# A change to a kernel

A Trainium2 kernel in raw Bass. Each change is traced through the code before it is run; then its result is given, and at the end why.

## The kernel

This version passes the check below.

~~~python
from contextlib import ExitStack
import concourse.bass as bass
from concourse import mybir
F32 = mybir.dt.float32
F32R = mybir.dt.float32r
I32 = mybir.dt.int32
ALU = mybir.AluOpType
ACT = mybir.ActivationFunctionType
P = 128
QUAD = 32
QUADS = P // QUAD
BLOCKS = 2
SMALL = 6
SLOTS_PER_BANK = 4
WARM_UP = 11
T_BANKS = 2
PICK_CHUNKS = 8
DVE_CHUNKS = 6
MAX_PICKED = 9
def dlrm_tower(nc, dense, ids, pick_ids, pick_tables, tables, w_pairs, w_dense, b1, w2, b2, w3, out):
    B, D = dense.shape
    NG = len(tables)
    NP, V, _ = pick_tables.shape
    NP -= 1
    PV = V // PICK_CHUNKS
    SLOTS = 1 + NG
    NF = SLOTS + NP
    ND = (NF - 1) // 2
    KP, KC, H1 = w_pairs.shape
    FC = NF // KC
    NW = FC + ND - 1
    H2 = w2.shape[1]
    N1, N2 = H1 // P, H2 // P
    NH = N1 // 2
    TILES = B // P
    NQ = -(-SLOTS // SLOTS_PER_BANK)
    RUN = P // QUADS // BLOCKS
    assert D == P and B == 512 and NF % 2 == 1 and NF <= QUAD and KP == FC * ND and RUN * QUAD == 512
    assert V % PICK_CHUNKS == 0 and PV <= P and NP % 2 == 1 and NP >= 5
    assert TILES == 4 and NQ == 5 and N1 % 2 == 0 and N2 == 2
    gram_dram = [[nc.dram_tensor(f"gram_dram{i}_{c}", (FC, NW, P), F32, kind="Internal").ap() for c in range(KC)]
                 for i in range(2)]
    with ExitStack() as ctx:
        def sb(name, shape, dt=F32):
            return ctx.enter_context(nc.sbuf_tensor(name, shape, dt))
        def psum(name, shape):
            return ctx.enter_context(nc.psum_tensor(name, shape, F32))
        def sem(name):
            return ctx.enter_context(nc.semaphore(name))
        table = [sb(f"table{i}", [PV, PICK_CHUNKS, D]) for i in range(2)]
        table_hi = [sb(f"table_hi{i}", [PV, PICK_CHUNKS, D], F32R) for i in range(2)]
        table_lo = [sb(f"table_lo{i}", [PV, PICK_CHUNKS, D], F32R) for i in range(2)]
        wanted = sb("wanted", [PV, NP + 1, B], I32)
        row_number = sb("row_number", [PV, PICK_CHUNKS])
        distance = sb("distance", [PV, PICK_CHUNKS - DVE_CHUNKS, B])
        row_negated = sb("row_negated", [PV, PICK_CHUNKS])
        onehot = [sb(f"onehot{i}", [PV, PICK_CHUNKS, B], F32R) for i in range(2)]
        picked_t = sb("picked_t", [P, NP, B])
        shared_t = sb("shared_t", [P, B // 2])
        ids_sb = sb("ids_sb", [P, TILES, NG], I32)
        rows = [sb(f"rows{i}", [P, SLOTS, D]) for i in range(2)]
        identity = sb("identity", [P, P])
        feat_t = [sb(f"feat_t{i}", [P, P, QUAD]) for i in range(2)]
        dense_t = sb("dense_t", [P, TILES, P])
        gram = [sb(f"gram{i}", [NF, NF, P]) for i in range(2)]
        pairs = [sb(f"pairs{i}", [KP, KC, P]) for i in range(2)]
        w_pairs_sb = sb("w_pairs_sb", [KP, KC, H1])
        w_dense_sb = sb("w_dense_sb", [P, 2, H1])
        w_dense_sum = sb("w_dense_sum", [P, H1])
        w2_sb = sb("w2_sb", [P, N1, H2])
        w3_sb = sb("w3_sb", [P, N2])
        b1_sb = sb("b1_sb", [P, N1])
        b2_sb = sb("b2_sb", [P, N2])
        h1 = [sb(f"h1_{i}", [P, N1, P]) for i in range(2)]
        h2 = [sb(f"h2_{i}", [P, N2, P]) for i in range(2)]
        y_all = sb("y_all", [1, B])
        transposed_ps = [psum(f"transposed_ps{i}", [P, SLOTS_PER_BANK, P]) for i in range(T_BANKS)]
        last_gram_ps = transposed_ps[0][:].rearrange("p n s -> p (n s)")
        gram_ps = [psum(f"gram_ps{k}", [P, 512]) for k in range(BLOCKS)]
        h1_ps = [psum(f"h1_ps{i}", [P, B]) for i in range(2)]
        h2_ps = [psum(f"h2_ps{i}", [P, 2, P]) for i in range(2)]
        picked_ps = h1_ps
        table_loaded = [sem(f"table_loaded{i}") for i in range(2)]
        first_wanted_loaded = [sem(f"first_wanted_loaded{k}") for k in range(2)]
        wanted_loaded = sem("wanted_loaded")
        row_number_made = sem("row_number_made")
        hi_made = sem("hi_made")
        lo_made = sem("lo_made")
        onehot_made_dve = sem("onehot_made_dve")
        row_negated_made = sem("row_negated_made")
        distance_made = sem("distance_made")
        onehot_made_act = sem("onehot_made_act")
        picked = sem("picked")
        picked_copied = sem("picked_copied")
        picked_placed = sem("picked_placed")
        ids_loaded = sem("ids_loaded")
        dense_loaded = [sem(f"dense_loaded{i}") for i in range(2)]
        weights_loaded = sem("weights_loaded")
        identity_zeroed = sem("identity_zeroed")
        identity_made = sem("identity_made")
        gathered = [[sem(f"gathered{i}_{f}") for f in range(NG)] for i in range(2)]
        transposed = sem("transposed")
        evacuated = sem("evacuated")
        pads_zeroed = sem("pads_zeroed")
        weights_summed = sem("weights_summed")
        dense_t_made = sem("dense_t_made")
        gram_done = sem("gram_done")
        gram_copied_act = sem("gram_copied_act")
        gram_copied_dve = sem("gram_copied_dve")
        gram_written = [[sem(f"gram_written{i}_{c}") for c in range(KC)] for i in range(2)]
        pairs_read = [[sem(f"pairs_read{i}_{c}") for c in range(KC)] for i in range(2)]
        layer1_done = [sem(f"layer1_done{half}") for half in range(2)]
        layer2_done = [sem(f"layer2_done{half}") for half in range(2)]
        layer3_done = sem("layer3_done")
        h1_made_act = sem("h1_made_act")
        h1_made_dve = sem("h1_made_dve")
        h2_made_act = sem("h2_made_act")
        h2_made_dve = sem("h2_made_dve")
        y_made = sem("y_made")
        out_written = sem("out_written")
        def wait_after_first(engine, semaphore, count):
            if not isinstance(count, int) or count > 0:
                engine.wait_ge(semaphore, count)
        def gathered_slots(t):
            return SLOTS if t < TILES // 2 else SLOTS - 1
        def quartet(t, q):
            return list(range(SLOTS_PER_BANK * q, min(SLOTS_PER_BANK * (q + 1), gathered_slots(t))))
        def picked_samples(kk, i):
            return slice(B // 2 if isinstance(kk, int) and 2 * kk + i == NP else 0, B)
        def placings(t):
            return t + 2 + max(0, t - TILES // 2 + 1)
        def wait_wanted(engine, kk, i):
            if isinstance(kk, int) and kk == 0:
                engine.wait_ge(first_wanted_loaded[i], 16)
            elif i == 0:
                engine.wait_ge(wanted_loaded, 16 * kk)
        def dve_chunks(kk, i):
            return PICK_CHUNKS if isinstance(kk, int) and kk == 0 and i == 0 else DVE_CHUNKS
        def onehots_of_dve(kk, i, c):
            k = 2 * kk + i
            return c + 1 if isinstance(k, int) and k == 0 else DVE_CHUNKS * k + (PICK_CHUNKS - DVE_CHUNKS) + c + 1
        def blocks(t):
            if t < TILES - 1:
                return [(gram_ps[k], RUN * k, RUN) for k in range(BLOCKS)]
            return [(gram_ps[0], 0, RUN), (gram_ps[1], RUN, RUN - SMALL), (last_gram_ps, QUAD - SMALL, SMALL)]
        def gram_copy(t, k, j):
            bank, first, count = blocks(t)[k]
            source = bank[QUAD * j:QUAD * j + NF, 0:QUAD * count].rearrange("f (r g) -> f g r", g=QUAD)[:, 0:NF, :]
            return gram[t % 2][:, :, QUAD * j + first:QUAD * j + first + count], source
        block = ctx.enter_context(nc.Block())
        N_WEIGHT_DMAS = 6
        @block.sync
        def _(sp):
            def load_table(kk, i):
                k = 2 * kk + i
                wait_after_first(sp, lo_made, k - 1)
                sp.dma_start(table[i][:], pick_tables[bass.ds(k, 1), :, :].rearrange(
                    "o (p c) d -> p (o c) d", c=PICK_CHUNKS)).then_inc(table_loaded[i], 16)
            def load_first_wanted(k):
                sp.dma_start(wanted[:, k, :], pick_ids[k:k + 1, :].to_broadcast([PV, B])).then_inc(first_wanted_loaded[k], 16)
            def load_wanted(kk):
                wait_after_first(sp, wanted_loaded, 16 * (kk - 1))
                sp.dma_start(wanted[:, bass.ds(2 * kk, 2), :], pick_ids[bass.ds(2 * kk, 2), :].unsqueeze(0).to_broadcast(
                    [PV, 2, B])).then_inc(wanted_loaded, 16)
            def load_dense(t):
                if t > 1:
                    sp.wait_ge(transposed, NQ * (t - 2) + 1)
                sp.dma_start(rows[t % 2][:, 0, :], dense[t * P:(t + 1) * P, :]).then_inc(dense_loaded[t % 2], 16)
            def write_gram(t, c):
                i, rows_f, first = t % 2, slice(FC * c, FC * (c + 1)), FC * c + 1
                end = min(first + NW, NF)
                sp.dma_start(gram_dram[i][c][:, 0:end - first, :], gram[i][rows_f, first:end, :]).then_inc(gram_written[i][c], 16)
                if first + NW > NF:
                    sp.dma_start(gram_dram[i][c][:, NF - first:, :], gram[i][rows_f, 0:first + NW - NF, :]).then_inc(
                        gram_written[i][c], 16)
            sp.dma_start(ids_sb[:], ids.rearrange("(t p) f -> p t f", p=P)).then_inc(ids_loaded, 16)
            load_first_wanted(0)
            load_table(0, 0)
            load_table(0, 1)
            load_first_wanted(1)
            load_dense(0)
            load_wanted(1)
            load_dense(1)
            with sp.Fori(1, NP // 2 - 1) as kk:
                load_table(kk, 0)
                load_table(kk, 1)
                load_wanted(kk + 1)
            load_table(NP // 2 - 1, 0)
            load_table(NP // 2 - 1, 1)
            load_wanted(NP // 2)
            load_table(NP // 2, 0)
            load_table(NP // 2, 1)
            sp.dma_start(w_pairs_sb[:], w_pairs).then_inc(weights_loaded, 16)
            sp.dma_start(w_dense_sb[:], w_dense).then_inc(weights_loaded, 16)
            sp.dma_start(w2_sb[:], w2.rearrange("(c p) n -> p c n", p=P)).then_inc(weights_loaded, 16)
            sp.dma_start(w3_sb[:], w3).then_inc(weights_loaded, 16)
            sp.dma_start(b1_sb[:], b1).then_inc(weights_loaded, 16)
            sp.dma_start(b2_sb[:], b2).then_inc(weights_loaded, 16)
            for t in range(TILES):
                i = t % 2
                if t + 2 < TILES:
                    load_dense(t + 2)
                sp.wait_ge(gram_copied_act, BLOCKS * t + len(blocks(t)))
                sp.wait_ge(gram_copied_dve, BLOCKS * t + len(blocks(t)))
                for c in range(KC):
                    write_gram(t, c)
                for c in range(KC):
                    sp.wait_ge(gram_written[i][c], (16 if c == 0 else 32) * (t // 2 + 1))
                    src = bass.AP(tensor=gram_dram[i][c].tensor, offset=gram_dram[i][c].offset,
                                  ap=[[(NW + 1) * P, FC], [P, ND], [1, P]])
                    sp.dma_start(pairs[i][:, c, :], src).then_inc(pairs_read[i][c], 16)
            sp.wait_ge(y_made, TILES)
            sp.dma_start(out, y_all[:]).then_inc(out_written, 16)
            sp.wait_ge(out_written, 16)
        @block.gpsimd
        def _(pool):
            pool.iota(row_number[:], [[1, PICK_CHUNKS]], base=0, channel_multiplier=PICK_CHUNKS,
                      allow_small_or_imprecise_dtypes=True).then_inc(row_number_made, 1)
            pool.memset(identity[:], 0.0).then_inc(identity_zeroed, 1)
            pool.wait_ge(identity_zeroed, 1)
            pool.affine_select(out=identity[:], in_=identity[:], compare_op=ALU.not_equal, fill=1.0, base=0,
                               pattern=[[-1, P]], channel_multiplier=1).then_inc(identity_made, 1)
            pool.wait_ge(ids_loaded, 16)
            for t in range(TILES):
                for f in range(gathered_slots(t) - 1):
                    q = (f + 1) // SLOTS_PER_BANK
                    if t > 1 and (f == 0 or (f + 1) % SLOTS_PER_BANK == 0):
                        pool.wait_ge(transposed, NQ * (t - 2) + q + 1)
                    pool.indirect_dma_start(
                        rows[t % 2][:, f + 1, :], None, tables[f],
                        bass.IndirectOffsetOnAxis(ap=ids_sb[:, t, f:f + 1], axis=0)).then_inc(gathered[t % 2][f], 16)
        @block.tensor
        def _(pe):
            def pick_chunks(kk, i, part, chunks):
                samples = picked_samples(kk, i)
                for c in chunks:
                    last = nc.tensor.matmul(picked_ps[i][:, samples], part[i][:, c, :], onehot[i][:, c, samples],
                                            start=part is table_hi and c == 0,
                                            stop=part is table_lo and c == PICK_CHUNKS - 1)
                return last
            def pick_begin(kk, i):
                k = 2 * kk + i
                wait_after_first(pe, picked_copied, k - 1)
                pe.wait_ge(hi_made, k + 1)
                for c in range(dve_chunks(kk, i)):
                    pe.wait_ge(onehot_made_dve, onehots_of_dve(kk, i, c))
                    pick_chunks(kk, i, table_hi, [c])
            def pick_end(kk, i):
                k = 2 * kk + i
                pe.wait_ge(lo_made, k + 1)
                n = dve_chunks(kk, i)
                last = pick_chunks(kk, i, table_lo, range(n))
                if n < PICK_CHUNKS:
                    pe.wait_ge(onehot_made_act, k)
                    pick_chunks(kk, i, table_hi, range(n, PICK_CHUNKS))
                    last = pick_chunks(kk, i, table_lo, range(n, PICK_CHUNKS))
                last.then_inc(picked, 1)
            def transpose_quartet(t, q):
                m = NQ * t + q
                if m >= T_BANKS:
                    pe.wait_ge(evacuated, m - T_BANKS + 1)
                for n, slot in enumerate(quartet(t, q)):
                    if slot == 0:
                        pe.wait_ge(dense_loaded[t % 2], 16 * (t // 2 + 1))
                    else:
                        pe.wait_ge(gathered[t % 2][slot - 1], 16 * (t // 2 + 1))
                    last = nc.tensor.transpose(transposed_ps[m % T_BANKS][:, n, :], rows[t % 2][:, slot, :], identity[:])
                last.then_inc(transposed, 1)
            def gram_products(t, k):
                if k == 0:
                    pe.wait_ge(evacuated, NQ * (t + 1))
                    pe.wait_ge(picked_placed, placings(t))
                bank, first, count = blocks(t)[k]
                if t > 0 and k < BLOCKS:
                    pe.wait_ge(gram_copied_act, BLOCKS * (t - 1) + k + 1)
                    pe.wait_ge(gram_copied_dve, BLOCKS * (t - 1) + k + 1)
                for r in range(count):
                    for j in range(QUADS):
                        sample = QUAD * j + first + r
                        last = nc.tensor.matmul(
                            bank[QUAD * j:QUAD * (j + 1), r * QUAD:(r + 1) * QUAD],
                            feat_t[t % 2][:, sample, :], feat_t[t % 2][:, sample, :],
                            start=True, stop=True, tile_position=(0, QUAD * j))
                last.then_inc(gram_done, 1)
            def layer1_dense(t):
                if t > 0:
                    pe.wait_ge(h1_made_act, NH * t)
                    pe.wait_ge(h1_made_dve, NH * t)
                pe.wait_ge(dense_t_made, t + 1)
                for n in range(N1):
                    half, m = divmod(n, NH)
                    nc.tensor.matmul(h1_ps[half][:, m * P:(m + 1) * P], w_dense_sum[:, n * P:(n + 1) * P],
                                     dense_t[:, t, :], start=m == 0, stop=False, skip_group_check=True)
            def layer1_pairs(t, chunks=range(KC)):
                for c in chunks:
                    pe.wait_ge(pairs_read[t % 2][c], 16 * (t // 2 + 1))
                    for n in range(N1):
                        half, m = divmod(n, NH)
                        last = nc.tensor.matmul(h1_ps[half][:, m * P:(m + 1) * P], w_pairs_sb[:, c, n * P:(n + 1) * P],
                                                pairs[t % 2][:, c, :], start=False, stop=c == KC - 1, skip_group_check=True)
                        if c == KC - 1 and m == NH - 1:
                            last.then_inc(layer1_done[half], 1)
            def layer2_half(t, m):
                if t > 0:
                    pe.wait_ge(h2_made_dve if m else y_made, t)
                for n in range(N1):
                    if m == 0:
                        half, mm = divmod(n, NH)
                        pe.wait_ge(h1_made_dve if half else h1_made_act, NH * t + mm + 1)
                    last = nc.tensor.matmul(h2_ps[m][:, 0, :], w2_sb[:, n, m * P:(m + 1) * P], h1[t % 2][:, n, :],
                                            start=n == 0, stop=n == N1 - 1)
                last.then_inc(layer2_done[m], 1)
            def layer3(t):
                for m in range(N2):
                    pe.wait_ge(h2_made_dve if m else h2_made_act, t + 1)
                    last = nc.tensor.matmul(h2_ps[0][0:1, 1, :], w3_sb[:, m:m + 1], h2[t % 2][:, m, :],
                                            start=m == 0, stop=m == N2 - 1)
                last.then_inc(layer3_done, 1)
            pe.wait_ge(identity_made, 1)
            for _ in range(WARM_UP):
                nc.tensor.matmul(gram_ps[0][:, 0:P], identity[:], identity[:], start=True, stop=True)
            for i in range(2):
                pick_begin(0, i)
                pick_end(0, i)
            transpose_quartet(0, 0)
            transpose_quartet(0, 1)
            with pe.Fori(1, NP // 2) as kk:
                for i in range(2):
                    pick_begin(kk, i)
                    pick_end(kk, i)
            transpose_quartet(0, 2)
            transpose_quartet(0, 3)
            for i in range(2):
                pick_begin(NP // 2, i)
                pick_end(NP // 2, i)
            transpose_quartet(0, 4)
            transpose_quartet(1, 0)
            transpose_quartet(1, 1)
            pe.wait_ge(pads_zeroed, 2)
            gram_products(0, 0)
            transpose_quartet(1, 2)
            transpose_quartet(1, 3)
            gram_products(0, 1)
            transpose_quartet(1, 4)
            transpose_quartet(2, 0)
            gram_products(1, 0)
            transpose_quartet(2, 1)
            transpose_quartet(2, 2)
            gram_products(1, 1)
            transpose_quartet(2, 3)
            pe.wait_ge(weights_loaded, 16 * N_WEIGHT_DMAS)
            pe.wait_ge(weights_summed, 1)
            layer1_dense(0)
            layer1_pairs(0)
            transpose_quartet(2, 4)
            layer2_half(0, 0)
            layer2_half(0, 1)
            gram_products(2, 0)
            layer3(0)
            transpose_quartet(3, 0)
            transpose_quartet(3, 1)
            gram_products(2, 1)
            layer1_dense(1)
            layer1_pairs(1)
            transpose_quartet(3, 2)
            layer2_half(1, 0)
            layer2_half(1, 1)
            layer1_dense(2)
            layer3(1)
            transpose_quartet(3, 3)
            transpose_quartet(3, 4)
            layer1_pairs(2, [0])
            for k in range(len(blocks(3))):
                gram_products(3, k)
            layer1_pairs(2, range(1, KC))
            layer2_half(2, 0)
            layer2_half(2, 1)
            layer1_dense(3)
            layer3(2)
            layer1_pairs(3)
            layer2_half(3, 0)
            layer2_half(3, 1)
            layer3(3)
        @block.vector
        def _(dve):
            def prepare_pick(kk, i):
                k = 2 * kk + i
                wait_after_first(dve, picked, k - 1)
                wait_wanted(dve, kk, i)
                samples = picked_samples(kk, i)
                for c in range(dve_chunks(kk, i)):
                    dve.tensor_scalar(onehot[i][:, c, samples], wanted[:, bass.ds(k, 1), samples], row_number[:, c:c + 1], None,
                                      ALU.is_equal).then_inc(onehot_made_dve, 1)
                dve.wait_ge(hi_made, k + 1)
                dve.tensor_tensor(table_lo[i][:], table[i][:], table_hi[i][:].bitcast(F32), ALU.subtract).then_inc(lo_made, 1)
            def place_picked(t, first, end):
                dve.tensor_copy(feat_t[t % 2][:, :, SLOTS + first:SLOTS + end].rearrange("d s f -> d f s"),
                                picked_t[:, first:end, t * P:(t + 1) * P]).then_inc(picked_placed, 1)
            def place_shared(t):
                first = (t - TILES // 2) * P
                dve.tensor_copy(feat_t[t % 2][:, :, SLOTS - 1], shared_t[:, first:first + P]).then_inc(picked_placed, 1)
            def free_features(t):
                dve.wait_ge(gram_done, BLOCKS * (t - 1))
                dve.wait_ge(dense_t_made, t - 1)
            def copy_dense(t):
                dve.wait_ge(evacuated, NQ * t + 1)
                dve.tensor_copy(dense_t[:, t, :], feat_t[t % 2][:, :, 0]).then_inc(dense_t_made, 1)
            def evacuate(t, q):
                m, slots = NQ * t + q, quartet(t, q)
                dve.wait_ge(transposed, m + 1)
                dve.tensor_copy(feat_t[t % 2][:, :, slots[0]:slots[-1] + 1].rearrange("d s f -> d f s"),
                                transposed_ps[m % T_BANKS][:, 0:len(slots), :]).then_inc(evacuated, 1)
            def copy_gram(t, k):
                dve.wait_ge(gram_done, BLOCKS * t + k + 1)
                for j in range(QUADS // 2, QUADS):
                    last = dve.tensor_copy(*gram_copy(t, k, j))
                last.then_inc(gram_copied_dve, 1)
            def relu1(t):
                dve.wait_ge(layer1_done[1], t + 1)
                for n in range(NH, N1):
                    dve.tensor_scalar(h1[t % 2][:, n, :], h1_ps[1][:, (n - NH) * P:(n - NH + 1) * P],
                                      b1_sb[:, n:n + 1], 0.0, ALU.add, ALU.max).then_inc(h1_made_dve, 1)
            def relu2(t):
                dve.wait_ge(layer2_done[1], t + 1)
                dve.tensor_scalar(h2[t % 2][:, 1, :], h2_ps[1][:, 0, :], b2_sb[:, 1:2], 0.0,
                                  ALU.add, ALU.max).then_inc(h2_made_dve, 1)
            for i in range(2):
                dve.memset(feat_t[i][:, :, NF:QUAD], 0.0).then_inc(pads_zeroed, 1)
            dve.wait_ge(row_number_made, 1)
            prepare_pick(0, 0)
            prepare_pick(0, 1)
            with dve.Fori(1, NP // 2) as kk:
                prepare_pick(kk, 0)
                prepare_pick(kk, 1)
            evacuate(0, 0)
            evacuate(0, 1)
            copy_dense(0)
            prepare_pick(NP // 2, 0)
            prepare_pick(NP // 2, 1)
            evacuate(0, 2)
            evacuate(0, 3)
            dve.wait_ge(picked_copied, NP - 1)
            place_picked(0, 0, NP - 1)
            evacuate(0, 4)
            dve.wait_ge(picked_copied, NP)
            place_picked(0, NP - 1, NP)
            evacuate(1, 0)
            evacuate(1, 1)
            place_picked(1, 0, NP)
            dve.wait_ge(weights_loaded, 16 * N_WEIGHT_DMAS)
            dve.tensor_tensor(w_dense_sum[:], w_dense_sb[:, 0, :], w_dense_sb[:, 1, :], ALU.add).then_inc(weights_summed, 1)
            copy_gram(0, 0)
            evacuate(1, 2)
            evacuate(1, 3)
            copy_gram(0, 1)
            evacuate(1, 4)
            copy_dense(1)
            free_features(2)
            evacuate(2, 0)
            place_picked(2, 0, NP)
            dve.wait_ge(picked_copied, NP + 1)
            place_shared(2)
            copy_gram(1, 0)
            evacuate(2, 1)
            evacuate(2, 2)
            copy_gram(1, 1)
            evacuate(2, 3)
            relu1(0)
            evacuate(2, 4)
            copy_dense(2)
            relu2(0)
            free_features(3)
            place_picked(3, 0, NP)
            place_shared(3)
            copy_gram(2, 0)
            evacuate(3, 0)
            evacuate(3, 1)
            copy_gram(2, 1)
            relu1(1)
            evacuate(3, 2)
            relu2(1)
            evacuate(3, 3)
            evacuate(3, 4)
            copy_dense(3)
            for k in range(len(blocks(3))):
                copy_gram(3, k)
            relu1(2)
            relu2(2)
            relu1(3)
            relu2(3)
        @block.scalar
        def _(act):
            def high_part(kk, i):
                act.wait_ge(table_loaded[i], 16 * (kk + 1))
                nc.scalar.copy(table_hi[i][:], table[i][:]).then_inc(hi_made, 1)
            def make_onehot(kk, i):
                k = 2 * kk + i
                wait_after_first(act, onehot_made_act, k - 1)
                wait_wanted(act, kk, i)
                samples = picked_samples(kk, i)
                for c in range(DVE_CHUNKS, PICK_CHUNKS):
                    last = nc.scalar.activation(distance[:, c - DVE_CHUNKS, samples], wanted[:, bass.ds(k, 1), samples], ACT.Abs,
                                                bias=row_negated[:, c:c + 1])
                last.then_inc(distance_made, 1)
                act.wait_ge(distance_made, k)
                nc.scalar.activation(onehot[i][:, DVE_CHUNKS:, samples], distance[:, :, samples], ACT.Relu, bias=1.0,
                                     scale=-1.0).then_inc(onehot_made_act, 1)
            def copy_picked(k, i):
                act.wait_ge(picked, k + 1)
                nc.scalar.copy(picked_t[:, bass.ds(k, 1), :], picked_ps[i][:]).then_inc(picked_copied, 1)
            def copy_gram(t, k):
                act.wait_ge(gram_done, BLOCKS * t + k + 1)
                for j in range(QUADS // 2):
                    last = nc.scalar.copy(*gram_copy(t, k, j))
                last.then_inc(gram_copied_act, 1)
            def relu1(t):
                act.wait_ge(layer1_done[0], t + 1)
                for n in range(NH):
                    nc.scalar.activation(h1[t % 2][:, n, :], h1_ps[0][:, n * P:(n + 1) * P], ACT.Relu,
                                         bias=b1_sb[:, n:n + 1]).then_inc(h1_made_act, 1)
            def relu2(t):
                act.wait_ge(layer2_done[0], t + 1)
                nc.scalar.activation(h2[t % 2][:, 0, :], h2_ps[0][:, 0, :], ACT.Relu, bias=b2_sb[:, 0:1]).then_inc(h2_made_act, 1)
            def copy_y(t):
                act.wait_ge(layer3_done, t + 1)
                nc.scalar.copy(y_all[:, t * P:(t + 1) * P], h2_ps[0][0:1, 1, :]).then_inc(y_made, 1)
            act.wait_ge(row_number_made, 1)
            nc.scalar.activation(row_negated[:], row_number[:], ACT.Copy,
                                 scale=-1.0).then_inc(row_negated_made, 1)
            act.wait_ge(row_negated_made, 1)
            high_part(0, 0)
            high_part(0, 1)
            make_onehot(0, 1)
            with act.Fori(0, NP // 2 - 1) as kk:
                for i in range(2):
                    copy_picked(2 * kk + i, i)
                    high_part(kk + 1, i)
                    make_onehot(kk + 1, i)
            copy_picked(NP - 3, 0)
            high_part(NP // 2, 0)
            make_onehot(NP // 2, 0)
            copy_picked(NP - 2, 1)
            high_part(NP // 2, 1)
            make_onehot(NP // 2, 1)
            copy_picked(NP - 1, 0)
            act.wait_ge(picked, NP + 1)
            nc.scalar.copy(shared_t[:], picked_ps[1][:, picked_samples(NP // 2, 1)]).then_inc(picked_copied, 1)
            act.wait_ge(weights_loaded, 16 * N_WEIGHT_DMAS)
            for t in range(2):
                for k in range(BLOCKS):
                    copy_gram(t, k)
            relu1(0)
            relu2(0)
            copy_gram(2, 0)
            copy_y(0)
            copy_gram(2, 1)
            relu1(1)
            relu2(1)
            copy_y(1)
            for k in range(len(blocks(3))):
                copy_gram(3, k)
            relu1(2)
            relu2(2)
            copy_y(2)
            relu1(3)
            relu2(3)
            copy_y(3)
def kernel(**inputs):
    import numpy as np
    import concourse.bacc as bacc
    from concourse.bass_utils import run_bass_kernel_spmd
    ids = np.asarray(inputs["ids"])
    dense = np.ascontiguousarray(inputs["r_dense_features"])
    B, NS = ids.shape
    D = dense.shape[1]
    NF = NS + 1
    ND = (NF - 1) // 2
    KC = 3
    tables = [np.asarray(inputs[f"tbl_{n}"]) for n in range(NS)]
    small = [n for n in range(NS) if tables[n].shape[0] == 1000]
    picked, shared = small[:MAX_PICKED], small[MAX_PICKED]
    gathered = [n for n in range(NS) if n not in picked and n != shared] + [shared]
    feature = np.array([0] + [n + 1 for n in gathered + picked])
    first, second = np.triu_indices(NF, k=1)
    row_of = np.zeros((NF, NF), np.int64)
    row_of[first, second] = row_of[second, first] = D + np.arange(len(first))
    f = np.arange(NF)[:, None]
    order = row_of[feature[f], feature[(f + 1 + np.arange(ND)[None, :]) % NF]].reshape(KC, -1)
    w1 = np.asarray(inputs["W_top1"])
    arrays = {
        "dense": dense,
        "ids": np.ascontiguousarray(ids[:, gathered]),
        "pick_ids": np.ascontiguousarray(ids[:, picked + [shared]].T),
        "pick_tables": np.stack([tables[n] for n in picked + [shared]]),
        "w_pairs": np.ascontiguousarray(w1[order].transpose(1, 0, 2)),
        "w_dense": np.ascontiguousarray(np.stack([w1[:D], w1[D + len(first):]], axis=1)),
        "b1": np.ascontiguousarray(np.asarray(inputs["b_top1"]).reshape(-1, P).T),
        "w2": np.ascontiguousarray(inputs["W_top2"]),
        "b2": np.ascontiguousarray(np.asarray(inputs["b_top2"]).reshape(-1, P).T),
        "w3": np.ascontiguousarray(np.asarray(inputs["W_top3"]).reshape(-1, P).T),
    }
    for n in gathered:
        arrays[f"tbl_{n}"] = np.ascontiguousarray(tables[n])
    nc = bacc.Bacc("TRN2", target_bir_lowering=False, num_devices=1)
    ap = {n: nc.dram_tensor(n, a.shape, mybir.dt.from_np(a.dtype), kind="ExternalInput").ap()
          for n, a in arrays.items()}
    out = nc.dram_tensor("out", (1, B), F32, kind="ExternalOutput").ap()
    dlrm_tower(nc, ap["dense"], ap["ids"], ap["pick_ids"], ap["pick_tables"], [ap[f"tbl_{n}"] for n in gathered],
               ap["w_pairs"], ap["w_dense"], ap["b1"], ap["w2"], ap["b2"], ap["w3"], out)
    result = run_bass_kernel_spmd(nc, [arrays], core_ids=[0])
    return result.results[0]["out"].reshape(B, 1)
~~~

## The check

Each version is built for the chip and then run in the instruction-level simulator with its race detector on. The run must end, and the outputs must be finite and agree with the reference within bounds. A version can fail by a data race, a semaphore race, a deadlock, NaN or inf, wrong values, a read of memory that it has not written, or a refusal by the build. The simulator fills memory that was never written with NaN and refuses most reads of bytes that still belong to an earlier tile.

## Change 1, to the kernel above

~~~diff
--- before.py
+++ after.py
@@ -291,8 +291,8 @@
                     half, m = divmod(n, NH)
                     nc.tensor.matmul(h1_ps[half][:, m * P:(m + 1) * P], w_dense_sum[:, n * P:(n + 1) * P],
                                      dense_t[:, t, :], start=m == 0, stop=False, skip_group_check=True)
-            def layer1_pairs(t, chunks=range(KC)):
-                for c in chunks:
+            def layer1_pairs(t):
+                for c in range(KC):
                     pe.wait_ge(pairs_read[t % 2][c], 16 * (t // 2 + 1))
                     for n in range(N1):
                         half, m = divmod(n, NH)
@@ -343,14 +343,14 @@
             gram_products(0, 1)
             transpose_quartet(1, 4)
             transpose_quartet(2, 0)
+            pe.wait_ge(weights_loaded, 16 * N_WEIGHT_DMAS)
+            pe.wait_ge(weights_summed, 1)
+            layer1_dense(0)
             gram_products(1, 0)
             transpose_quartet(2, 1)
             transpose_quartet(2, 2)
             gram_products(1, 1)
             transpose_quartet(2, 3)
-            pe.wait_ge(weights_loaded, 16 * N_WEIGHT_DMAS)
-            pe.wait_ge(weights_summed, 1)
-            layer1_dense(0)
             layer1_pairs(0)
             transpose_quartet(2, 4)
             layer2_half(0, 0)
@@ -365,14 +365,13 @@
             transpose_quartet(3, 2)
             layer2_half(1, 0)
             layer2_half(1, 1)
-            layer1_dense(2)
-            layer3(1)
             transpose_quartet(3, 3)
             transpose_quartet(3, 4)
-            layer1_pairs(2, [0])
+            layer1_dense(2)
             for k in range(len(blocks(3))):
                 gram_products(3, k)
-            layer1_pairs(2, range(1, KC))
+            layer3(1)
+            layer1_pairs(2)
             layer2_half(2, 0)
             layer2_half(2, 1)
             layer1_dense(3)
@@ -556,9 +555,9 @@
             copy_gram(2, 1)
             relu1(1)
             relu2(1)
-            copy_y(1)
             for k in range(len(blocks(3))):
                 copy_gram(3, k)
+            copy_y(1)
             relu1(2)
             relu2(2)
             copy_y(2)
~~~

### Trace

1. The diff, in order.
 - `layer1_pairs` loses its `chunks` argument and always runs all `KC` chunks.
 - `pe.wait_ge(weights_loaded, ...)`, `pe.wait_ge(weights_summed, 1)` and `layer1_dense(0)` move from after `transpose_quartet(2, 3)` to before `gram_products(1, 0)`. Touched: `h1_ps[0]`, `h1_ps[1]`, `w_dense_sum`, `dense_t`.
 - `layer1_dense(2)` moves behind `transpose_quartet(3, 4)`; `layer3(1)` moves behind the three `gram_products(3, k)`; `layer1_pairs(2, [0])` merges into the later call.
 - On ScalarE, `copy_y(1)` moves behind `copy_gram(3, k)`. Touched: `h2_ps[0]`, `y_all`, `y_made`.

2. `layer1_pairs` now covers c = 0, 1, 2. The split calls for t=2 covered [0] then [1, 2], so the matmul set is the same, and `layer1_done` still rises once per half at c = 2.

3. Are the operands of the early `layer1_dense(0)` ready? `w_dense_sum` is covered by `weights_summed`. That increment on VectorE follows `evacuate(1, 1)` and `place_picked(1, 0, NP)`, both fed by transposes already issued. `dense_t_made` >= 1 comes from `copy_dense(0)`, earlier still. No cycle arises, and the inputs are written.

4. Is the destination free? `picked_ps = h1_ps`, so `layer1_dense(0)` overwrites the pick banks. For t=0 it has no `h1_made` wait. The last users are pick k = NP-1 in bank `h1_ps[0]` and k = NP in `h1_ps[1]`; ScalarE reads them in `copy_picked(NP - 1, 0)` (`picked_copied` = NP) and in the `shared_t` copy (`picked_copied` = NP+1).

5. `h1_ps[0]`: VectorE runs `dve.wait_ge(picked_copied, NP)` and then `place_picked(0, NP - 1, NP)`, giving `picked_placed` = 2. `gram_products(0, 0)` waits for `placings(0)` = 2. That read is ordered ahead of the write.

6. `h1_ps[1]`: which wait on TensorE implies `picked_copied` = NP+1? TensorE's own wait in `pick_begin` reaches only NP-1 (k = NP). VectorE waits for NP+1 just before `place_shared(2)`.
 - In the old order, `transpose_quartet(2, 3)` has m = 13 and waits `evacuated` >= 12, which is `evacuate(2, 1)` (m = 11), behind `place_shared(2)`. Also `gram_products(1, 0)` waited `gram_copied_act` >= 1, behind the shared copy on ScalarE. Both preceded `layer1_dense(0)`.
 - In the new order the last transpose before it is (2, 0), m = 10, waiting `evacuated` >= 9, which is `evacuate(1, 3)` (m = 8). That stands before the NP+1 wait.

7. Does another route exist?
 - `weights_summed` is issued after `place_picked(1, 0, NP)`; the VectorE waits up to there reach `picked_copied` NP only.
 - `weights_loaded` comes from SP, whose last table load waits on `lo_made`, not on the shared copy.
 - `gram_products(0, 1)` has t = 0, hence no `gram_copied_act` wait. `gathered` and `dense_loaded` depend on `transposed` only.
 - `dense_t_made` >= 1 is older than the last picks.
 No wait reaches the `shared_t` copy.

8. Do the accesses meet? ScalarE reads `picked_ps[1][:, 256:512]`. TensorE writes `h1_ps[1]` from column 0 for NH blocks of 128, on all 128 partitions. H1 is not printed, so byte overlap depends on NH, but `h1_ps[1]` is one 2 KiB bank. The Trainium skill's PSUM page says that a TensorE write and a ScalarE access to one bank and quadrant collide even at disjoint columns. On a usual schedule the copy ends long before, as several transposes and a gram intervene; only time separates them, however.

9. The tail. `transpose_quartet(3, 3)` (m = 18) waits `evacuated` >= 17, and (3, 4) waits 18, which is `evacuate(3, 2)`, behind `relu1(1)`; `layer1_done` = 2 is already issued. `layer1_dense(2)` waits `h1_made` 2·NH and `dense_t_made` 3, both produced without it. No cycle.

10. ScalarE reaches `copy_gram(3, k)` before `copy_y(1)`. It needs `gram_done` 7 to 9, issued before `layer3(1)`. `layer2_half(2, 0)` then waits `y_made` >= 2, from `copy_y(1)` after `layer3(1)`. Consistent on both queues.

11. Reuse of `gram[1]` and `pairs[1]` at t = 3: `layer1_pairs(1)` still precedes `gram_products(3, 0)`, so its `pairs_read` waits cover `gram[1]`, and its matmul reads of `pairs[1]` are covered by the later `gram_done`, behind which stand the `gram_copied_act` and `gram_copied_dve` that SP waits for. `gram[0]` and `pairs[0]` have no later writer after t = 2, so deferring chunk 0 frees nothing early.

12. Weighing: the tail closes and no deadlock appears. The one fault is the unordered pair between the ScalarE read into `shared_t` and the TensorE write of `h1_ps[1]`. Values would probably stay right by timing, so the race detector is the expected reporter.

Verdict before the run: it fails with a data race (chance of passing: 6 in 100).

### Result

The version failed with a data race.

~~~text
PsumBankConflict: PSUM bank conflict (core 0): PE WRITE(h1_ps1) and the earlier Activation READ(h1_ps1) both use PSUM bank 5, partitions 0-31, and nothing orders them: the earlier instruction is Activation instruction #48 and engine PE is only synchronized with Activation instructions through #47.
Prior Instruction I-1761 : ACT TensorCopy wait:S[picked]>=10 out=[dt.float32@shared_t_set:[[256, 128], [1, 256]]] in=[dt.float32@h1_ps1_set+256:[[512, 128], [1, 256]]]  update:S[picked_copied]++1
Current Instruction I-828 :  PE Matmult out=[dt.float32@h1_ps1_set:[[512, 128], [1, 128]]] in=[dt.float32@dense_t_set:[[512, 128], [1, 128]], dt.float32@w_dense_sum_set+256:[[512, 128], [1, 128]]] start_tensor_calc=True stop_tensor_calc=False tile_size=(128, 128) tile_position=(0, 0) 
~~~

## Trying a fix

Step 6 found this fault: Activation #48 (`picked`>=10) is the `shared_t` copy, #47 likely `copy_picked(NP - 1, 0)`; the PE write at `w_dense_sum`+256 is `layer1_dense(0)` entering `h1_ps1`. TensorE must wait for `picked_copied` = NP + 1 before it.

~~~diff
--- before.py
+++ after.py
@@ -346,4 +346,5 @@
             pe.wait_ge(weights_loaded, 16 * N_WEIGHT_DMAS)
             pe.wait_ge(weights_summed, 1)
+            pe.wait_ge(picked_copied, NP + 1)
             layer1_dense(0)
             gram_products(1, 0)
~~~

The shared copy is the last of NP + 1 increments of `picked_copied`, all from ScalarE, so the wait covers the read of `h1_ps1` before TensorE reuses it. That copy needs only `picked` >= NP + 1, which the last `pick_end` supplies earlier in TensorE's own queue, so no cycle arises. The reordered tail has not yet been shown clean by a run, but its waits on `y_made`, `gram_done` and `h1_made` close; that risk looks small. Chance of passing: 95 in 100.

The patched version passed the check.

The run confirms that the added wait closes the reported pair and that the tail passes with it; the patched version was not run on a chip. The patch cures the fault and keeps every move of the change. It gives up one overlap: placed ahead of all of `layer1_dense(0)`, the wait also holds the matmuls into `h1_ps[0]`, which do not need it. No other place needs mending.

## Why change 1 failed

The rule that decides is on the Trainium skill's PSUM page: a TensorE write and a ScalarE read of one bank and quadrant at the same time raise `PSUM_COLLISION`, even at disjoint columns, and can return wrong data. Before the change, the waits in front of `layer1_dense(0)` covered the shared copy without naming it. A chip would be harmed if the two overlap in time; whether they would is not run.

The trace in hindsight. The verdict was right. Step 6 decided it, and the waits that it names in the old order hold; a third, in `gram_products(1, 1)` for `gram_copied_act` >= 2, stood behind the copy as well. Step 7 rightly closed the other routes. Its remark that `gathered` and `dense_loaded` depend on `transposed` only is false, without effect on the verdict: the gathers also stand behind `ids_loaded`, and the load of `dense` for t = 2 stands behind SP's waits for `lo_made` and `wanted_loaded`. None of these reaches the shared copy.

One detail of step 3 is false, without effect on the verdict: `place_picked(1, 0, NP)` is not fed by a transpose. It copies `picked_t`, which ScalarE filled from the picks, and those were issued earlier as well.

Step 8 left byte overlap open because H1 is not printed. The message settles it: the second half starts at `w_dense_sum` column 256, so NH = 2, and layer 1 writes columns 0 to 255 while the copy reads 256 to 511. Only the bank is shared. The remark that the copy usually ends long before is a guess about timing, not run.

The tail of steps 9 to 11 stands unchanged in the patched version, which supports those closures.

To carry over. When the first matmul into a PSUM bank reused from an earlier phase is moved earlier, list every wait it formerly stood behind and check that some wait still covers the last access, read or write, by each other engine to the same bank and quadrant, even where the columns are disjoint.
